# A change to a kernel

A Trainium2 kernel in raw Bass. Each change is traced through the code before it is run; then its result is given, and at the end why.

## The inputs

The reference program's inputs, by name, type and shape:

~~~text
x: float32 [1, 256, 1024]
ctx_4096: float32 [1, 4096, 1024]
L0_xattn_Wq: float32 [1024, 1024]
L0_xattn_bq: float32 [1024]
L0_xattn_Wk: float32 [1024, 1024]
L0_xattn_bk: float32 [1024]
L0_attn_Wq_down: float32 [1024, 128]
L0_attn_Wq_up: float32 [128, 1024]
L0_attn_Wq_rope: float32 [1024, 8192]
L0_attn_Wkv_down: float32 [1024, 128]
L0_attn_Wk_up: float32 [128, 1024]
L0_attn_Wv_up: float32 [128, 1024]
L0_attn_Wk_rope: float32 [1024, 64]
L0_attn_Wo: float32 [1024, 1024]
L0_ffn_W1: float32 [4096, 1024]
L0_ffn_b1: float32 [4096]
L0_ffn_W2: float32 [1024, 4096]
L0_ffn_b2: float32 [1024]
~~~

## The kernel

This version passes the check below. Parts that the changes do not touch are left out, as marked.

~~~python
import math
from contextlib import ExitStack
import concourse.bass as bass
from concourse import mybir
ALU = mybir.AluOpType
ACT = mybir.ActivationFunctionType
AX = mybir.AxisListType
F32 = mybir.dt.float32
F32R = mybir.dt.float32r
BF16 = mybir.dt.bfloat16
F16 = mybir.dt.float16
ds = bass.ds
P = 128
HALF = 512
CH = 4
EPS = 1e-5
MAGIC = 12582912.0
QMAX = 127.0
TINY_SCALE = 1e-8
THRESHOLD = 3.0
ROPE, HEAD, NHEADS, LATENT = 64, 8, 128, 128
GROUP = 4
SLOTS = 3
class Chain:
    def __init__(self, eng, sem, base=0):
        self.eng, self.sem, self.base, self.n = eng, sem, base, 0
    def __call__(self, ins):
        self.n += 1
        ins.then_inc(self.sem, 1)
        self.eng.wait_ge(self.sem, self.base + self.n)
def f32(ap):
    return ap.bitcast(F32)
def product(pe, out, left, right, start, stop):
    (lh, ll), (rh, rl) = left, right
    pe.matmul(out, lh, rh, start=start, stop=False, skip_group_check=True)
    pe.matmul(out, lh, rl, start=False, stop=False, skip_group_check=True)
    return pe.matmul(out, ll, rh, start=False, stop=stop, skip_group_check=True)
def build(nc, x, ctx_in, Wq, bq, Wk, bk, Wqd, Wqu, Wqr, Wkvd, Wku, Wvu, Wkr, Wo, W1, b1, W2, b2, out):
    _, T, D = x.shape
    _, S, _ = ctx_in.shape
    F = W1.shape[0]
    QT, KT = T // P, D // P
    NCTX = S // HALF
    NF = F // P
    NG = NHEADS // GROUP
# ... lines 46 to 60 left out
    with top:
        def sb(scope, name, shape, dt=F32):
            return scope.enter_context(nc.sbuf_tensor(name, shape, dt))
        def sem(name):
            return top.enter_context(nc.semaphore(name))
        bank = [top.enter_context(nc.psum_tensor(f"bank{i}", [P, HALF], F32)) for i in range(8)]
        ring = [sb(top, f"ring{i}", [P, CH * D]) for i in range(2)]
        xr = sb(top, "xr", [P, QT, D])
        ident = sb(top, "ident", [P, P])
        zero = sb(top, "zero", [P, HALF], F32R)
# ... lines 71 to 74 left out
        mv = sb(top, "mv", [P, QT, 2])
        exp_table = sb(top, "exp_table", [P, 1])
        lnv = sb(top, "lnv", [P, 8, QT])
        act_all = sb(top, "act_all", [P, 4, KT, T], F32R)
        act_h = [act_all[:, i, :, :] for i in range(2)]
        act_l = [act_all[:, 2 + i, :, :] for i in range(2)]
# ... lines 81 to 86 left out
        ln_chain, ln_var, ln_sqrt, ln_y = sem("ln_chain"), sem("ln_var"), sem("ln_sqrt"), sem("ln_y")
        out_done = sem("out_done")
        def raw(i, t=CH):
            return ring[i][:, :].rearrange("p (t d) -> p t d", t=t)
# ... lines 91 to 94 left out
        def landed(eng, i, n):
            eng.wait_ge(ring_ready[i], n * 16 + 16)
        USE_WQ, USE_WK, USE_SCORES, USE_ATTEND, USE_ROPE = 0, 1, 2, 6, 10
        NW = NG + 2
        USE_W1 = USE_ROPE + NW // 2
# ... lines 100 to 125 stand in the diff
        def transpose_rows(pe, nat, n, ready, base=0, free=None):
            for t in range(QT):
                pe.wait_ge(ln_y, n * QT + t + 1)
                for k in range(KT):
                    if free is not None and t == 0 and k == KT // 2:
                        free()
                    c = (k % 2) * T + t * P
                    last = pe.transpose(bank[base + k // 2][:, c:c + P], nat[:, t, k * P:(k + 1) * P], ident[:, :])
                    if t == QT - 1 and k % 2:
                        last.then_inc(ready, 1)
        xs = ExitStack()
        with xs:
# ... lines 138 to 162 left out
            def maximum_panel(dve, b, uses, out):
                dve.wait_ge(panel_ready[b], uses * 16 + 16)
                dve.tensor_reduce(out, panel[b][:, :], axis=AX.X, op=ALU.max, apply_absolute_value=True).then_inc(panel_max, 1)
# ... lines 166 to 173 left out
            with nc.Block() as block:
                @block.sync
                def _(sp):
                    for t in range(QT):
                        sp.dma_start(xr[:, t, :], x_t[:, t, :]).then_inc(in_x[t], 16)
# ... lines 179 to 195 left out
                def _(pool):
# ... lines 197 to 199 left out
                    pool.affine_select(out=ident[:, :], in_=ident[:, :], compare_op=ALU.not_equal, fill=1.0,
                                       base=0, pattern=[[-1, P]], channel_multiplier=1).then_inc(consts, 1)
# ... lines 202 to 217 left out
                def _(pe):
                    pe.wait_ge(consts, 3)
                    transpose_rows(pe, ynat, 0, tb_ready)
                    def turn(c, k):
                        u = YT + KT * c + k
                        pe.wait_ge(tb_lo, u - 3)
                        for j in range(CH):
                            last = pe.transpose(bank[u % 4][:, j * P:(j + 1) * P],
                                                raw(c)[:, j, k * P:(k + 1) * P], ident[:, :])
                        last.then_inc(tb_ready, 1)
# ... lines 228 to 277 left out
                    def high(u, dst):
                        act.wait_ge(tb_ready, u + 1)
                        act.activation(dst, bank[u % 4][:, :], ACT.Copy).then_inc(tb_hi, 1)
# ... lines 281 to 397 left out
                    def turn(b, k):
                        for j in range(CH):
                            last = pe.transpose(bank[k % 4][:, j * P:(j + 1) * P],
                                                raw(b)[:, j, k * P:(k + 1) * P], ident[:, :])
                        last.then_inc(sb_ready, 1)
# ... lines 403 to 433 left out
                    def high(b, k, count):
                        act.wait_ge(sb_ready, count)
                        act.activation(WT_h[b][:, k, :], bank[k % 4][:, :], ACT.Copy).then_inc(sb_hi, 1)
                    def step(c, b, ahead):
                        for k in range(KT):
                            if ahead:
                                if k == 0:
                                    act.wait_ge(s_ready, c * 2 + 2)
                                high(1 - b, k, c * KT + (KT + k + 1))
                            if k % 4 == 3:
                                t = k // 4
                                act.wait_ge(s_ready, c * 2 + (2 + t + 1))
                                act.activation(scores[:, t, ds(c * HALF, HALF)], bank[4 + 2 * b + t][:, :],
                                               ACT.Identity, bias=qbk[:, t:t + 1]).then_inc(s_out, 1)
# ... lines 448 to 496 left out
            with at:
# ... lines 498 to 506 left out
                with nc.Block() as block:
# ... lines 508 to 530 left out
                    def _(pe):
                        pe.sem_inc(pt_ready, 2)
                        pe.sem_inc(pv_done, 1)
                        for a in range(4):
                            pe.matmul(bank[4 + a][:, :], zero[:, 0:P], zero[:, :], start=True, stop=False,
                                      skip_group_check=True)
                        def turn(c1, b):
                            pe.wait_ge(p_ready, c1 * 2 + 2)
                            for t in range(CH):
                                for q in range(QT):
                                    last = pe.transpose(bank[2 * b + t // 2][:, (t % 2) * T + q * P:(t % 2) * T + (q + 1) * P],
                                                        prob[b][:, q, t * P:(t + 1) * P], ident[:, :])
                                if t % 2:
                                    last.then_inc(pt_ready, 1)
# ... lines 545 to 573 left out
                    def _(act):
                        def exps(c1, b):
                            for q in range(QT):
                                act.activation(prob[b][:, q, :], scores[:, q, ds(c1 * HALF, HALF)], ACT.Exp,
                                               bias=nbias[:, q:q + 1], scale=float(D) ** -0.5,
                                               accum_out=sums[:, q, ds(c1, 1)]).then_inc(p_ready, 1)
                        def turned(c1, b):
                            for h in range(2):
                                act.wait_ge(pt_ready, c1 * 2 + (2 + h + 1))
                                act.activation(pt_h[b][:, 2 * h:2 * h + 2, :].rearrange("p t q -> p (t q)"),
                                               bank[2 * b + h][:, :], ACT.Copy).then_inc(pt_hi, 1)
                        exps(0, 0)
                        turned(0, 0)
                        def step(c, b, n_next):
                            act.wait_ge(pt_ready, c * 2 + 2)
                            exps(c + 1, 1 - b)
                            act.wait_ge(pv_done, c + 1)
                            high_rows(act, 1 - b, n_next)
                            turned(c + 1, 1 - b)
# ... lines 593 to 598 left out
                    def _(dve):
                        dve.sem_inc(pt_lo, 2)
                        def low_p(c1, b):
                            for h in range(2):
                                dve.wait_ge(pt_hi, c1 * 2 + (h + 1))
                                dve.tensor_tensor(pt_l[b][:, 2 * h:2 * h + 2, :].rearrange("p t q -> p (t q)"),
                                                  bank[2 * b + h][:, :],
                                                  f32(pt_h[b][:, 2 * h:2 * h + 2, :].rearrange("p t q -> p (t q)")),
                                                  ALU.subtract).then_inc(pt_lo, 1)
# ... lines 608 to 623 left out
                        link = Chain(dve, att_chain)
# ... lines 625 to 643 left out
        inl1, mag1 = sb(top, "inl1", [P, KT]), sb(top, "mag1", [P, KT])
        inl2, mag2 = sb(top, "inl2", [P, NF]), sb(top, "mag2", [P, NF])
        colmax1, colmax2 = sb(top, "colmax1", [P, KT]), sb(top, "colmax2", [P, NF])
        sw1, rw1 = sb(top, "sw1", [P, NF]), sb(top, "rw1", [P, NF])
# ... lines 648 to 654 stand in the diff
        oT = onat[:, :, :].rearrange("p t d -> p (t d)").rearrange("p (k q) -> p k q", k=KT)
        ml = ExitStack()
        with ml:
            QBUF = 3
            VW = 32
            V16 = sb(ml, "V16", [P, QT, NHEADS, VW], BF16)
            vrest = onat
# ... lines 662 to 682 left out
            def store_content(sp, u, i):
                tiles = slice(2 * u, 2 * u + 2)
                for s in range(SLOTS):
                    part = con_l if s == 2 - i else con_h
                    sp.dma_start(content_dram[i][tiles, s * P:(s + 1) * P, :].rearrange("t p q -> p t q"),
                                 f32(part[i][:, tiles, :])).then_inc(stored[u], 16)
            w_hi, w_lo = sem("w_hi"), sem("w_lo")
            wo_up, wo_hi, wo_pool, wo_dve = [sem("wo_up0"), sem("wo_up1")], sem("wo_hi"), sem("wo_pool"), sem("wo_dve")
            x2_ready = sem("x2_ready")
# ... lines 692 to 694 left out
            def split_w(pool, g):
# ... lines 696 to 699 left out
                for i in range(2):
                    pool.wait_ge(w_hi, g * 2 + i + 1)
                    pool.tensor_tensor(half_of(l, i), half_of(r, i), f32(half_of(h, i)), ALU.subtract).then_inc(w_lo, 1)
            SHIFT = 10.0 * math.log(2.0)
            filled, cleared, perm = sem("filled"), sem("cleared"), sem("perm")
            with ExitStack() as pr, nc.Block() as block:
# ... lines 706 to 712 left out
                def _(sp):
# ... lines 714 to 716 left out
                    for b in range(QBUF):
                        sp.dma_start(f32(kmix[0:ROPE, b * GROUP:(b + 1) * GROUP, :]),
                                     f32(krope[0:ROPE, 1, :]).unsqueeze(1).to_broadcast([ROPE, GROUP, T])).then_inc(k_spread, 16)
# ... lines 720 to 834 left out
            o_staged, o_norm = sem("o_staged"), sem("o_norm")
# ... lines 836 to 838 left out
            RSQRT = float(HEAD + ROPE) ** -0.5
# ... lines 840 to 892 left out
            with ExitStack() as hd:
# ... lines 894 to 1161 left out
                def heads_vector(dve, link):
                    def maxima(g, h):
                        if valid(g):
                            dve.wait_ge(mx_ready, g * GROUP + h + 1)
                            dve.tensor_reduce(nmax[g % 2][:, :, h:h + 1], bank[3 + h % 2][:, :].rearrange("p (t k) -> p t k", t=QT),
                                              axis=AX.X, op=ALU.max, negate=True).then_inc(nm_ready, 1)
# ... lines 1168 to 1176 left out
                    def low_p(g, h):
                        if valid(g):
                            dve.wait_ge(p_hi, g * GROUP + h + 1)
                            dve.tensor_tensor(pl[g % 2][:, h, :, :].rearrange("p k q -> p (k q)"), bank[5 + h % 2][:, :],
                                              ph[g % 2][:, h, :, :].rearrange("p k q -> p (k q)"), ALU.subtract).then_inc(p_lo, 1)
                    def maximum_w1(n):
                        dve.wait_ge(w1_ready, (n - LATE) * 16 + 16)
                        dve.tensor_reduce(am1[:, n:n + 1], w1p[:, :], axis=AX.X, op=ALU.max,
                                          apply_absolute_value=True).then_inc(w1_max, 1)
# ... lines 1186 to 1216 left out
                    dve.tensor_tensor(WO_l[KT - 1], wo_raw(KT - 1), f32(WO_h[KT - 1]), ALU.subtract).then_inc(wo_dve, 1)
# ... lines 1218 to 1224 left out
                def heads_gpsimd(pool):
                    def values():
                        for kt in range(QT):
                            for h in range(2):
# ... lines 1229 to 1231 left out
                                pool.tensor_tensor(value_part(kt, h, 2), r, value_part(kt, h, 1), ALU.subtract).then_inc(val_ready, 1)
# ... lines 1233 to 1239 left out
                    for k in (4, 5, 6):
                        pool.wait_ge(wo_hi, k - 3)
                        pool.wait_ge(st_ready, FREE_LOW[k] * GROUP)
                        pool.tensor_tensor(WO_l[k], wo_raw(k), f32(WO_h[k]), ALU.subtract).then_inc(wo_pool, 1)
# ... lines 1244 to 1258 stand in the diff
            hp_ready, h_scaled, hm, ab_ready, r_max = (sem(n) for n in ("hp_ready", "h_scaled", "hm", "ab_ready", "r_max"))
            NW1 = NF // CH
            EARLY = 2
            W_AFTER = [[k for k in (EARLY + 2 * p, EARLY + 2 * p + 1) if k < KT] for p in range(KT // 2)]
            TILES_AT = ((), (0,), (), (1,), (), (2,), (), (3,))
            TILES_AT_FIRST = ((), (), (), (), (0, 1), (2,), (3,), ())
            TILES_AT_LAST = ((), (0,), (), (), (1,), (), (2,), (3,))
            MAXIMA_AT_LAST = ((), (0,), (1,), (2, 3))
            SCALE_AT = ((), (), (0,), (1,), (2,), (3,), (), ())
            SCALE_AT_FIRST = ((), (0,), (1,), (2, 3), (), (), (), ())
            def turn_rowmax(pe, src):
                for t in range(QT):
# ... lines 1271 to 1283 stand in the diff
            def copy_inverse(dve, link, n):
                dve.wait_ge(row_spread, n + 1)
                link(dve.tensor_copy(rsx[:, :], bank[5][:, 0:T]))
            def copy_factor(act, n, dst):
                act.wait_ge(row_spread, n + 1)
                act.activation(dst[:, :], bank[4][:, T:2 * T], ACT.Copy).then_inc(sx_copied, 1)
# ... lines 1290 to 1293 left out
            y_chain, y_bias, y_turned, y_out = sem("y_chain"), sem("y_bias"), sem("y_turned"), sem("y_out")
# ... lines 1295 to 1302 left out
            def ffn2_sync(sp):
# ... lines 1304 to 1307 left out
                for t in range(QT):
                    sp.wait_ge(y_out, QT + t + 1)
                    sp.dma_start(out_t[:, t, :], xr[:, t, :]).then_inc(out_done, 16)
                sp.wait_ge(out_done, QT * 16)
            def ffn2_tensor(pe):
                pe.sem_inc(j_done, KT)
                pe.sem_inc(j_ready, KT)
# ... lines 1315 to 1322 left out
                pe.wait_ge(sx_copied, 2)
# ... lines 1324 to 1328 left out
                pe.wait_ge(t_ready, (NW1 + 2) * CH)
                def turn(c1, b, k):
                    pe.wait_ge(j_rnd, c1 * KT + (k + 1))
                    for j in range(CH):
                        last = pe.transpose(bank[k % 4][:, j * P:(j + 1) * P], raw(b)[:, j, k * P:(k + 1) * P], ident[:, :])
                    last.then_inc(j_ready, 1)
# ... lines 1335 to 1370 left out
            def ffn2_scalar(act):
                def scale_rows(c1, b, n, j):
                    if j == 0:
                        landed(act, b, n)
                    act.activation(raw(b)[:, j, :], raw(b)[:, j, :], ACT.Copy,
                                   scale=rw2[:, CH * b + j:CH * b + j + 1]).then_inc(t2_ready, 1)
                def high(c1, k):
                    act.wait_ge(j_rnd, c1 * KT + (4 + k + 1))
                    act.wait_ge(j_done, c1 * KT + (k + 1))
                    act.activation(V_h[:, k, :], rnd[k % 4][:, :], ACT.Copy).then_inc(j_hi, 1)
# ... lines 1381 to 1425 left out
            def ffn2_vector(dve):
                dve.sem_inc(j_rnd, 4 + KT)
                link = Chain(dve, q2_chain)
# ... lines 1429 to 1442 left out
                def rounded(c1, k, nq):
                    dve.wait_ge(j_ready, c1 * KT + (k + 1))
                    dve.wait_ge(j_lo, c1 * KT + (k + 1))
                    m = mag2[:, ds(nq * KT + k, 1)]
                    dve.tensor_scalar(rnd[k % 4][:, :], bank[k % 4][:, :], m, m, ALU.add, ALU.subtract).then_inc(j_rnd, 1)
# ... lines 1448 to 1454 left out
                def step(c, b, nq, ahead, more, first=False):
                    for k in range(KT):
                        if k < KT - LAG:
                            if not first:
                                rounded(c, k + LAG, nq)
                        elif ahead:
                            rounded(c + 1, k + LAG - KT, nq + b)
                        if more and b == 0:
                            scaled(nq * KT + (KT + k))
                            codes(nq * KT + (KT + k))
                        elif more:
                            low_h(nq * KT + (KT + k))
# ... lines 1467 to 1473 left out
                dve.wait_ge(sx_copied, 2)
                for b in range(2):
                    dve.wait_ge(j_done, (NCH - 1 + b) * KT + KT)
                    for r in range(CH * b, CH * b + CH):
                        dve.scalar_tensor_tensor(out=yo[:, r, :], in0=bank[4 + r // 2][:, (r % 2) * T:(r % 2 + 1) * T],
                                                 scalar=sw2[:, r:r + 1], in1=sx2[:, :],
                                                 op0=ALU.mult, op1=ALU.mult).then_inc(y_chain, 1)
                for h in range(2):
                    dve.wait_ge(y_turned, h + 1)
                    for t in range(QT):
                        v = xr[:, t, :].rearrange("q (p r) -> q r p", r=KT)[:, 4 * h:4 * h + 4, :]
                        dve.tensor_tensor(v, bank[2 * t + h][:, :].rearrange("q (r p) -> q r p", p=P), v,
                                          ALU.add).then_inc(y_out, 1)
            with nc.Block() as block:
                @block.sync
                def _(sp):
# ... lines 1490 to 1501 left out
                    for b in range(2):
                        sp.wait_ge(hb_ready, KT * (NW1 - 1 + b))
                        load(sp, b, raw(b), w2_t[:, CH * b:CH * b + CH, 0:D])
# ... lines 1505 to 1507 left out
                def _(pe):
                    heads_tensor(pe)
                    pe.sem_inc(hp_ready, CH)
                    def turn(c1, b, k):
                        pe.wait_ge(b_ready, c1 * KT + (k + 1))
                        for j in range(CH):
# ... lines 1514 to 1537 stand in the diff
                            if slot in TURN_AT:
                                if slot == 0:
                                    pe.wait_ge(t_ready, c * CH + 2 * CH)
                                turn(c + 1, 1 - b, TURN_AT.index(slot))
                            if part == 0:
                                pe.wait_ge(h_scaled, c * CH + (j + 1))
# ... lines 1544 to 1568 stand in the diff
                        step(i * 2 + 2, 0)
                    step(NW1 - 1, 1)
                    ffn2_tensor(pe)
                @block.scalar
                def _(act):
                    def scale_rows(b, n, j, inverse):
                        if j == 0:
                            landed(act, b, n)
                        act.activation(raw(b)[:, j, :], raw(b)[:, j, :], ACT.Copy, scale=inverse).then_inc(t_ready, 1)
                    def high(c1, b, k):
                        act.wait_ge(b_ready, c1 * KT + (4 + k + 1))
                        act.activation(W_h[b][:, k, :], rnd[k % 4][:, :], ACT.Copy).then_inc(b_hi, 1)
                    def biased(c, b, j):
                        act.wait_ge(h_scaled, c * CH + (CH + j + 1))
                        n = c * CH + j
                        tile = hT[:, ds(n, 1), :].rearrange("p a q -> p (a q)")
                        act.activation(absh[:, b, j, :], tile, ACT.Abs, bias=b1c[:, ds(n, 1)]).then_inc(ab_ready, 1)
                        act.activation(tile, tile, ACT.Identity, bias=b1c[:, ds(n, 1)])
                    def step(c, b, n2, inverse, first=False, tiles=TILES_AT):
                        act.wait_ge(hp_ready, c * CH + CH)
                        for k in range(KT):
                            high(c + 1, 1 - b, k)
                            for j in (SCALE_AT_FIRST if first else SCALE_AT)[k]:
                                scale_rows(b, n2, j, inverse(j))
                            for j in tiles[k]:
# ... lines 1594 to 1630 stand in the diff
                    with act.Fori(0, NW1 // 2 - 2) as i:
                        step(i * 2 + 1, 1, i + (USE_W1 + 1), w1_rows(i * 2 + 3))
                        step(i * 2 + 2, 0, i + (USE_W1 + 2), w1_rows(i * 2 + 4))
                    step(NW1 - 3, 1, USE_W1 + NW1 // 2 - 1, w1_rows(NW1 - 1))
                    step(NW1 - 2, 0, USE_W2, w2_rows(0))
                    step(NW1 - 1, 1, USE_W2, w2_rows(1), tiles=TILES_AT_LAST)
                    ffn2_scalar(act)
                @block.gpsimd
                def _(pool):
                    heads_gpsimd(pool)
                    pool.sem_inc(b_lo, 4)
                    def low(c1, b, k):
# ... lines 1643 to 1650 stand in the diff
                        for b in (1, 0):
                            for k in range(KT):
                                low(i * 2 + (2 - b), b, k)
                    ffn2_gpsimd(pool)
                @block.vector
                def _(dve):
                    link = Chain(dve, q1_chain)
                    heads_vector(dve, link)
                    dve.sem_inc(b_ready, 4)
                    dve.sem_inc(h_scaled, CH)
                    def rounded(c1, k, mag):
                        dve.wait_ge(hb_ready, c1 * KT + (k + 1))
                        dve.wait_ge(b_lo, c1 * KT + (k + 1))
                        m = mag[:, k:k + 1]
                        dve.tensor_scalar(rnd[k % 4][:, :], bank[k % 4][:, :], m, m, ALU.add, ALU.subtract).then_inc(b_ready, 1)
                    def columns(c0, b, j0, count, base):
                        dve.wait_ge(ab_ready, c0 * CH + (j0 + count))
                        link = Chain(dve, hm, base)
                        n = ds(c0 * CH + j0, count)
                        link(dve.tensor_reduce(colmax2[:, n], absh[:, b, j0:j0 + count, :], axis=AX.X, op=ALU.max))
                        link(dve.tensor_scalar(inl2[:, n], colmax2[:, n], THRESHOLD, None, ALU.is_le))
                        dve.tensor_scalar_mul(mag2[:, n], inl2[:, n], MAGIC).then_inc(hm, 1)
                    def rows(c0, b, j):
                        n = c0 * CH + j
# ... lines 1675 to 1681 stand in the diff
                                columns(prev, 1 - b, 0, CH, prev * 3)
                            if prev is not None and k == 1:
                                dve.wait_ge(hm, prev * 3 + 2)
                            if prev is not None and k in (1, 2, 3, 4):
# ... lines 1686 to 1694 stand in the diff
                                    dve.wait_ge(hm, c * 3 + 3 * own + 2)
                                    rows(c, b, own)
                    link(dve.tensor_reduce(rowmax2[:, :], am2[:, :].rearrange("p (r c) -> p r c", c=CH), axis=AX.X, op=ALU.max))
                    link(dve.tensor_scalar(sw2[:, :], rowmax2[:, :], 1.0 / QMAX, TINY_SCALE, ALU.mult, ALU.max))
                    link(dve.reciprocal(rw2[:, :], sw2[:, :]))
                    def add_heads(q, h):
# ... lines 1701 to 1770 stand in the diff
                    step(NW1 - 1, 1, NW1 - 2, mag2, tiles=TILES_AT_LAST, end=True)
                    ffn2_vector(dve)
_INS = ["x", "ctx_4096", "L0_xattn_Wq", "L0_xattn_bq", "L0_xattn_Wk", "L0_xattn_bk", "L0_attn_Wq_down", "L0_attn_Wq_up",
        "L0_attn_Wq_rope", "L0_attn_Wkv_down", "L0_attn_Wk_up", "L0_attn_Wv_up", "L0_attn_Wk_rope", "L0_attn_Wo",
# ... lines 1775 to 1792 left out
~~~

## The check

Each version is built for the chip and then run in the instruction-level simulator with its race detector on. The run must end, and the outputs must be finite and agree with the reference within bounds. A version can fail by a data race, a semaphore race, a deadlock, NaN or inf, wrong values, a read of memory that it has not written, or a refusal by the build. The simulator fills memory that was never written with NaN and refuses most reads of bytes that still belong to an earlier tile.

## Change 1, to the kernel above

~~~diff
--- before.py
+++ after.py
@@ -100,26 +100,25 @@
         USE_W2 = USE_W1 + 4
         def load_exp(act, value):
             act.activation(exp_table[:, :], value, ACT.Exp)
-        LN_LINKS = 8
+        LN_LINKS = 7
         def layernorm_stats(dve, n, t):
             link = Chain(dve, ln_chain, (n * QT + t) * LN_LINKS)
             for j in range(2):
                 link(dve.bn_stats(stats[:, t, j, :], xr[:, t, j * HALF:(j + 1) * HALF]))
             link(dve.bn_aggr(mv[:, t, :], stats[:, t, :, :]))
             dve.tensor_scalar_add(lnv[:, 0, t:t + 1], mv[:, t, 1:2], EPS).then_inc(ln_var, 1)
+            link(dve.tensor_scalar(lnv[:, 3, t:t + 1], mv[:, t, 1:2], EPS, -0.5, ALU.add, ALU.mult))
         def layernorm_root(act, n, t):
             act.wait_ge(ln_var, n * QT + t + 1)
             act.activation(lnv[:, 1, t:t + 1], lnv[:, 0, t:t + 1], ACT.Sqrt).then_inc(ln_sqrt, 1)
         def layernorm_factor(dve, n, t):
-            link = Chain(dve, ln_chain, (n * QT + t) * LN_LINKS + 3)
-            var, root, r, rr, w, v, rstd = (lnv[:, i, t:t + 1] for i in range(7))
+            link = Chain(dve, ln_chain, (n * QT + t) * LN_LINKS + 4)
+            root, r, half_var, w = (lnv[:, i, t:t + 1] for i in range(1, 5))
+            rstd = lnv[:, 6, t:t + 1]
             dve.wait_ge(ln_sqrt, n * QT + t + 1)
             link(dve.reciprocal(r, root))
-            link(dve.tensor_tensor(rr, r, r, ALU.mult))
-            dve.wait_ge(ln_var, n * QT + t + 1)
-            link(dve.tensor_tensor(w, rr, var, ALU.mult))
-            link(dve.tensor_scalar(v, w, -0.5, 1.5, ALU.mult, ALU.add))
-            link(dve.tensor_tensor(rstd, v, r, ALU.mult))
+            link(dve.scalar_tensor_tensor(out=w, in0=r, scalar=r, in1=half_var, op0=ALU.mult, op1=ALU.mult))
+            link(dve.scalar_tensor_tensor(out=rstd, in0=w, scalar=1.5, in1=r, op0=ALU.add, op1=ALU.mult))
         def layernorm_rows(dve, n, t, ynat):
             dve.tensor_scalar(ynat[:, t, :], xr[:, t, :], mv[:, t, 0:1], lnv[:, 6, t:t + 1],
                               ALU.subtract, ALU.mult).then_inc(ln_y, 1)
@@ -648,7 +647,7 @@
         sw2, rw2, rowmax2 = (sb(top, n, [P, KT]) for n in ("sw2", "rw2", "rowmax2"))
         sx2 = sb(top, "sx2", [P, T])
         rows_q = sb(top, "rows_q", [P, 4, T])
-        sx1, rsx, rowmax = (rows_q[:, i, :] for i in range(3))
+        sx1, rsx = (rows_q[:, i, :] for i in range(2))
         stage = [sb(top, f"stage{i}", [P, T]) for i in range(2)]
         rowc = sb(top, "rowc", [P, 3, QT])
         onat = sb(top, "onat", [P, QT, D])
@@ -1244,15 +1243,25 @@
         ff = ExitStack()
         with ff:
             hT = sb(ff, "hT", [P, NF, T])
-            yT, absy = hT[:, 0:KT, :], hT[:, KT:2 * KT, :]
+            yT, ym = hT[:, 0:KT, :], hT[:, KT:2 * KT, :]
             runmax, absh = sb(ff, "runmax", [P, T]), sb(ff, "absh", [P, 2, CH, T])
             rnd = [sb(ff, f"rnd{i}", [P, HALF]) for i in range(4)]
             W_all = sb(ff, "W_all", [P, 4, KT, HALF], F32R)
             W_h, W_l = ([W_all[:, 2 * b + i, :, :] for b in range(2)] for i in range(2))
             x2_done = sem("x2_done")
-            y3_ready, y3_out, q1_chain, ab1, q1_b, q1_hi, q1_lo = (
-                sem(n) for n in ("y3_ready", "y3_out", "q1_chain", "ab1", "q1_b", "q1_hi", "q1_lo"))
-            q1_scaled, y_inl, y_max = (sem(n) for n in ("q1_scaled", "y_inl", "y_max"))
+            y3_ready, q1_chain, q1_b, q1_hi, q1_lo = (
+                sem(n) for n in ("y3_ready", "q1_chain", "q1_b", "q1_hi", "q1_lo"))
+            ln_shift, y_act, y_dve = sem("ln_shift"), sem("y_act"), sem("y_dve")
+            y_inl, y_masked, y_masked7, m_ready = (sem(n) for n in ("y_inl", "y_masked", "y_masked7", "m_ready"))
+            ys_act, ys_pool, ys_ready, t_first = (sem(n) for n in ("ys_act", "ys_pool", "ys_ready", "t_first"))
+            rowm = sb(ff, "rowm", [P, 2, QT])
+            COLS = [slice(h * HALF, (h + 1) * HALF) for h in range(2)]
+            def shift_row(t):
+                return lnv[:, 5, t:t + 1]
+            def acc_first(j):
+                return bank[6 + j // 2][:, (j % 2) * T:(j % 2 + 1) * T]
+            def acc(j):
+                return bank[4 + j][:, 0:T]
             row_turned, row_factor, row_spread, sx_copied = (
                 sem(n) for n in ("row_turned", "row_factor", "row_spread", "sx_copied"))
             t_ready, hb_ready, b_ready, b_hi, b_lo = (sem(n) for n in ("t_ready", "hb_ready", "b_ready", "b_hi", "b_lo"))
@@ -1271,13 +1280,13 @@
                     last = pe.transpose(bank[4][:, t * P:(t + 1) * P], src[:, t * P:(t + 1) * P], ident[:, :])
                 last.then_inc(row_turned, 1)
             def row_factors(dve, link, n):
-                dve.wait_ge(row_turned, n + 1)
+                dve.wait_ge(row_turned, n)
                 link(dve.tensor_reduce(rowc[:, 0, :], bank[4][:, 0:T].rearrange("p (t k) -> p t k", t=QT), axis=AX.X, op=ALU.max))
                 link(dve.tensor_scalar(rowc[:, 1, :], rowc[:, 0, :], 1.0 / QMAX, TINY_SCALE, ALU.mult, ALU.max))
                 dve.reciprocal(rowc[:, 2, :], rowc[:, 1, :]).then_inc(row_factor, 1)
             def spread_factors(pe, n):
                 pe.wait_ge(row_factor, n + 1)
-                for i, out in enumerate((bank[4][:, T:2 * T], bank[5][:, 0:T])):
+                for i, out in enumerate((bank[4][:, T:2 * T], bank[5][:, 0:T])[:n + 1]):
                     for t in range(QT):
                         last = pe.transpose(out[:, t * P:(t + 1) * P], rowc[:, 1 + i, t:t + 1].to_broadcast([P, P]), ident[:, :])
                 last.then_inc(row_spread, 1)
@@ -1514,24 +1523,79 @@
                             last = pe.transpose(bank[k % 4][:, j * P:(j + 1) * P], raw(b)[:, j, k * P:(k + 1) * P], ident[:, :])
                         last.then_inc(hb_ready, 1)
                     TURN_AT = (0, 1, 3, 4, 6, 7, 9, 10)
+                    def y_turned():
+                        pe.wait_ge(o_staged, NG)
+                        for t in range(QT):
+                            for k in range(KT):
+                                if k % 4 == 0 and t == 0:
+                                    pe.wait_ge(y_act, k // 4 + 1)
+                                elif k == 0:
+                                    pe.wait_ge(y_dve, 1)
+                                elif k == 4:
+                                    pe.wait_ge(y_act, 3)
+                                c = (k % 2) * T + t * P
+                                last = pe.transpose(bank[4 + k // 2][:, c:c + P], onat[:, t, k * P:(k + 1) * P], ident[:, :])
+                                if t == QT - 1 and k % 2:
+                                    last.then_inc(y3_ready, 1)
+                            if t == 0:
+                                pe.wait_ge(t_first, CH)
+                                pe.wait_ge(x2_done, 2)
+                                for k in range(EARLY):
+                                    turn(0, 0, k)
+                    def masked_rows():
+                        for h in range(2):
+                            pe.wait_ge(y_masked, 4 + 2 * h)
+                            if h:
+                                pe.wait_ge(y_masked7, 2)
+                            for t in range(QT):
+                                for k in range(4):
+                                    last = pe.transpose(bank[4 + 2 * h + t][:, k * P:(k + 1) * P],
+                                                        ym[:, 4 * h + k, t * P:(t + 1) * P], ident[:, :])
+                                last.then_inc(m_ready, 1)
+                    def y_scaled():
+                        pe.wait_ge(row_factor, 1)
+                        for a in (6, 7):
+                            pe.matmul(bank[a][:, :], zero[:, 0:P], zero[:, :], start=True, stop=False, skip_group_check=True)
+                        for k in range(KT):
+                            if k % 4 == 0:
+                                pe.wait_ge(ys_act, k // 4 + 1)
+                                pe.wait_ge(ys_pool, k // 4 + 1)
+                            for t in range(QT):
+                                c = (k % 2) * T + t * P
+                                last = pe.transpose(bank[2 + k // 2][:, c:c + P], onat[:, t, k * P:(k + 1) * P], ident[:, :])
+                            if k % 2:
+                                last.then_inc(ys_ready, 1)
                     def first_step():
+                        pe.wait_ge(q1_b, 2)
+                        turn(0, 0, 2)
                         for k in range(KT):
                             pe.wait_ge(b_lo, 4 + k + 1)
                             pe.wait_ge(q1_lo, k + 1)
                             for j in range(CH):
-                                last = product(pe, bank[4 + j][:, 0:T],
+                                last = product(pe, acc_first(j),
                                                (W_h[0][:, k, j * P:(j + 1) * P], W_l[0][:, k, j * P:(j + 1) * P]),
-                                               (act_h[0][:, k, :], act_l[0][:, k, :]), k == 0, k == KT - 1)
+                                               (act_h[0][:, k, :], act_l[0][:, k, :]), False, k == KT - 1)
                                 if k == KT - 1:
                                     last.then_inc(hp_ready, 1)
-                            if k < 2:
-                                turn(0, 0, KT - 2 + k)
+                            if k == 0:
+                                pe.wait_ge(q1_b, 4)
+                                turn(0, 0, 3)
+                                turn(0, 0, 4)
+                            elif k == 1:
+                                turn(0, 0, 5)
+                                turn(0, 0, 6)
+                            elif k == 2:
+                                turn(0, 0, 7)
+                                pe.wait_ge(t_first, 2 * CH)
+                                turn(1, 1, 0)
                             else:
-                                if k == 2:
-                                    pe.wait_ge(t_ready, 2 * CH)
                                 turn(1, 1, k - 2)
+                            if k == KT - 2:
+                                pe.wait_ge(q1_b, 6)
+                                spread_factors(pe, 0)
                         for k in (KT - 2, KT - 1):
                             turn(1, 1, k)
+                        pe.wait_ge(sx_copied, 1)
                     def step(c, b):
                         for slot in range(4 * CH):
                             j, part = slot // 4, slot % 4
@@ -1544,25 +1608,14 @@
                             for kk in (2 * part, 2 * part + 1):
                                 if j == 0:
                                     pe.wait_ge(b_lo, c * KT + (4 + kk + 1))
-                                last = product(pe, bank[4 + j][:, 0:T],
+                                last = product(pe, acc(j),
                                                (W_h[b][:, kk, j * P:(j + 1) * P], W_l[b][:, kk, j * P:(j + 1) * P]),
                                                (act_h[0][:, kk, :], act_l[0][:, kk, :]), kk == 0, kk == KT - 1)
                             if part == 3:
                                 last.then_inc(hp_ready, 1)
-                    pe.wait_ge(t_ready, CH)
-                    for k in range(4):
-                        if k % 2 == 0:
-                            pe.wait_ge(x2_done, k + 2)
-                        turn(0, 0, k)
-                    pe.wait_ge(o_staged, NG)
-                    transpose_rows(pe, onat, 2, y3_ready, base=4)
-                    pe.wait_ge(y_max, KT)
-                    pe.wait_ge(y3_out, KT // 2)
-                    turn_rowmax(pe, rowmax)
-                    turn(0, 0, 4)
-                    spread_factors(pe, 0)
-                    turn(0, 0, 5)
-                    pe.wait_ge(sx_copied, 1)
+                    y_turned()
+                    masked_rows()
+                    y_scaled()
                     first_step()
                     with pe.Fori(0, NW1 // 2 - 1) as i:
                         step(i * 2 + 1, 1)
@@ -1594,37 +1647,41 @@
                                 if j == 0 and not first:
                                     act.wait_ge(r_max, c * CH - (CH - 1))
                                 biased(c, b, j)
+                    act.sem_inc(t_ready, 2 * CH)
                     heads_scalar(act)
-                    act.wait_ge(q1_chain, 2)
-                    for j in range(CH):
-                        scale_rows(0, USE_W1, j, rw1[:, j:j + 1])
+                    act.activation(exp_table[:, :], ident[:, 0:1], ACT.Sqrt)
+                    def y_row(t, h):
+                        act.wait_ge(ln_shift, t + 1)
+                        act.activation(onat[:, t, COLS[h]], xr[:, t, COLS[h]], ACT.Identity, scale=lnv[:, 6, t:t + 1],
+                                       bias=shift_row(t)).then_inc(y_act, 1)
                     layernorm_root(act, 2, 0)
+                    for h in range(2):
+                        y_row(0, h)
                     layernorm_root(act, 2, 1)
-                    for j in (0, 1):
-                        scale_rows(1, USE_W1, j, rw1[:, CH + j:CH + j + 1])
-                    for kk in range(KT // 2):
-                        act.wait_ge(y3_ready, kk + 1)
-                        pair = slice(2 * kk, 2 * kk + 2)
-                        act.activation(absy[:, pair, :].rearrange("p k q -> p (k q)"), bank[4 + kk][:, :], ACT.Abs).then_inc(ab1, 1)
-                    for kk in range(KT // 2):
-                        pair = slice(2 * kk, 2 * kk + 2)
-                        act.activation(yT[:, pair, :].rearrange("p k q -> p (k q)"), bank[4 + kk][:, :], ACT.Copy).then_inc(y3_out, 1)
-                    for j in (2, 3):
-                        scale_rows(1, USE_W1, j, rw1[:, CH + j:CH + j + 1])
-                    act.wait_ge(x2_ready, 2 * QT)
-                    for k in range(EARLY):
-                        high(0, 0, k)
+                    y_row(1, 1)
+                    for kk in range(KT // 2 - 1):
+                        act.wait_ge(y_inl, kk + 1)
+                        for i in range(2):
+                            k = 2 * kk + i
+                            act.activation(ym[:, k, :], bank[4 + kk][:, i * T:(i + 1) * T], ACT.Copy,
+                                           scale=inl1[:, k:k + 1]).then_inc(y_masked, 1)
+                    act.wait_ge(row_factor, 1)
+                    for h in range(2):
+                        act.activation(onat[:, 0, COLS[h]], onat[:, 0, COLS[h]], ACT.Copy,
+                                       scale=rowc[:, 2, 0:1]).then_inc(ys_act, 1)
                     def high_y(p):
                         for k in (2 * p, 2 * p + 1):
                             act.wait_ge(q1_b, k + 1)
                             act.activation(act_h[0][:, k, :], yT[:, k, :], ACT.Copy).then_inc(q1_hi, 1)
-                    copy_factor(act, 0, sx1)
+                    for k in range(EARLY):
+                        high(0, 0, k)
                     high_y(0)
                     for p in range(KT // 2):
                         if p < KT // 2 - 1:
                             high_y(p + 1)
                         for k in W_AFTER[p]:
                             high(0, 0, k)
+                    copy_factor(act, 0, sx1)
                     w1_rows = lambda c2: lambda j: rw1[:, ds(c2 * CH + j, 1)]
                     w2_rows = lambda b: lambda j: rw2[:, CH * b + j:CH * b + j + 1]
                     step(0, 0, USE_W1 + 1, w1_rows(2), first=True, tiles=TILES_AT_FIRST)
@@ -1643,8 +1700,18 @@
                         pool.wait_ge(b_hi, c1 * KT + (k + 1))
                         pool.tensor_tensor(W_l[b][:, k, :], rnd[k % 4][:, :], f32(W_h[b][:, k, :]),
                                            ALU.subtract).then_inc(b_lo, 1)
+                    pool.wait_ge(q1_chain, 2)
+                    for b in range(2):
+                        landed(pool, b, USE_W1)
+                        for j in range(CH):
+                            pool.tensor_scalar(raw(b)[:, j, :], raw(b)[:, j, :], rw1[:, CH * b + j:CH * b + j + 1], None,
+                                               ALU.mult).then_inc(t_first, 1)
                     pool.wait_ge(x2_ready, 2 * QT)
                     pool.memset(runmax[:, :], 0.0).then_inc(r_max, 1)
+                    pool.wait_ge(row_factor, 1)
+                    for h in range(2):
+                        pool.tensor_scalar(onat[:, 1, COLS[h]], onat[:, 1, COLS[h]], rowc[:, 2, 1:2], None,
+                                           ALU.mult).then_inc(ys_pool, 1)
                     for k in range(KT):
                         low(0, 0, k)
                     with pool.Fori(0, NW1 // 2) as i:
@@ -1675,7 +1742,7 @@
                         dve.wait_ge(r_max, n + 1)
                         dve.scalar_tensor_tensor(out=runmax[:, :], in0=absh[:, b, j, :], scalar=inl2[:, ds(n, 1)], in1=runmax[:, :],
                                                  op0=ALU.mult, op1=ALU.max).then_inc(r_max, 1)
-                    def step(c, b, prev, mag, tiles=TILES_AT, end=False):
+                    def step(c, b, prev, mag, tiles=TILES_AT, first=False, end=False):
                         for k in range(KT):
                             rounded(c + 1, k, mag)
                             if prev is not None and k == 0:
@@ -1686,9 +1753,10 @@
                                 rows(prev, 1 - b, k - 1)
                             for j in tiles[k]:
                                 n = c * CH + j
-                                dve.wait_ge(hp_ready, c * CH + (CH + j + 1))
+                                dve.wait_ge(hp_ready, c * CH + (CH + (j // 2 * 2 + 2 if first else j + 1)))
                                 dve.scalar_tensor_tensor(out=hT[:, ds(n, 1), :].rearrange("p a q -> p (a q)"),
-                                                         in0=bank[4 + j][:, 0:T], scalar=sw1[:, ds(n, 1)], in1=sx1[:, :],
+                                                         in0=acc_first(j) if first else acc(j),
+                                                         scalar=sw1[:, ds(n, 1)], in1=sx1[:, :],
                                                          op0=ALU.mult, op1=ALU.mult).then_inc(h_scaled, 1)
                                 for own in MAXIMA_AT_LAST[j] if end else ():
                                     columns(c, b, own, 1, c * 3 + 3 * own)
@@ -1701,70 +1769,69 @@
                         dve.wait_ge(x2_ready, 2 * q + h + 1)
                         c = slice(h * HALF, (h + 1) * HALF)
                         dve.tensor_tensor(xr[:, q, c], bank[2 * q + h][:, :], xr[:, q, c], ALU.add).then_inc(x2_done, 1)
+                    def shift(t):
+                        dve.scalar_tensor_tensor(out=shift_row(t), in0=mv[:, t, 0:1], scalar=-1.0, in1=lnv[:, 6, t:t + 1],
+                                                 op0=ALU.mult, op1=ALU.mult).then_inc(ln_shift, 1)
                     for h in range(2):
                         add_heads(0, h)
                     dve.wait_ge(x2_done, 2)
                     layernorm_stats(dve, 2, 0)
                     add_heads(1, 0)
                     layernorm_factor(dve, 2, 0)
-                    layernorm_rows(dve, 2, 0, onat)
+                    shift(0)
                     add_heads(1, 1)
                     dve.wait_ge(x2_done, 4)
                     layernorm_stats(dve, 2, 1)
                     layernorm_factor(dve, 2, 1)
-                    layernorm_rows(dve, 2, 1, onat)
+                    shift(1)
+                    dve.tensor_scalar(onat[:, 1, COLS[0]], xr[:, 1, COLS[0]], mv[:, 1, 0:1], lnv[:, 6, 1:2],
+                                      ALU.subtract, ALU.mult).then_inc(y_dve, 1)
                     def columns_y(kk):
-                        dve.wait_ge(ab1, kk + 1)
+                        dve.wait_ge(y3_ready, kk + 1)
                         pair = slice(2 * kk, 2 * kk + 2)
-                        link(dve.tensor_reduce(colmax1[:, pair], absy[:, pair, :], axis=AX.X, op=ALU.max))
+                        link(dve.tensor_reduce(colmax1[:, pair], bank[4 + kk][:, :].rearrange("p (k q) -> p k q", k=2),
+                                               axis=AX.X, op=ALU.max, apply_absolute_value=True))
                         dve.tensor_scalar(inl1[:, pair], colmax1[:, pair], THRESHOLD, None, ALU.is_le).then_inc(y_inl, 1)
-                    def rows_y(kk):
-                        dve.wait_ge(y_inl, kk + 1)
-                        for k in (2 * kk, 2 * kk + 1):
-                            if k == 0:
-                                dve.tensor_scalar_mul(rowmax[:, :], absy[:, 0, :], inl1[:, 0:1]).then_inc(y_max, 1)
-                                continue
-                            dve.wait_ge(y_max, k)
-                            dve.scalar_tensor_tensor(out=rowmax[:, :], in0=absy[:, k, :], scalar=inl1[:, k:k + 1], in1=rowmax[:, :],
-                                                     op0=ALU.mult, op1=ALU.max).then_inc(y_max, 1)
+                    def row_maximum(h, t):
+                        dve.wait_ge(m_ready, 2 * h + t + 1)
+                        link(dve.tensor_reduce(rowm[:, h, t:t + 1], bank[4 + 2 * h + t][:, :], axis=AX.X, op=ALU.max,
+                                               apply_absolute_value=True))
                     for kk in range(KT // 2):
                         columns_y(kk)
-                        if kk:
-                            rows_y(kk - 1)
                     dve.wait_ge(y_inl, KT // 2)
+                    for k in (KT - 2, KT - 1):
+                        dve.tensor_scalar_mul(ym[:, k, :], bank[7][:, (k % 2) * T:(k % 2 + 1) * T],
+                                              inl1[:, k:k + 1]).then_inc(y_masked7, 1)
                     link(dve.tensor_scalar_mul(mag1[:, :], inl1[:, :], MAGIC))
-                    rows_y(KT // 2 - 1)
-                    rounded(0, 0, mag1)
-                    row_factors(dve, link, 0)
-                    for k in range(1, EARLY):
-                        rounded(0, k, mag1)
-                    copy_inverse(dve, link, 0)
-                    def scaled_y(p):
-                        pair = slice(2 * p, 2 * p + 2)
-                        dve.tensor_tensor(yT[:, pair, :], yT[:, pair, :], rsx[:, :].unsqueeze(1).to_broadcast([P, 2, T]),
-                                          ALU.mult).then_inc(q1_scaled, 1)
+                    for h in range(2):
+                        for t in range(QT):
+                            row_maximum(h, t)
+                    link(dve.tensor_tensor(rowc[:, 0, :], rowm[:, 0, :], rowm[:, 1, :], ALU.max))
+                    link(dve.tensor_scalar(rowc[:, 1, :], rowc[:, 0, :], 1.0 / QMAX, TINY_SCALE, ALU.mult, ALU.max))
+                    dve.reciprocal(rowc[:, 2, :], rowc[:, 1, :]).then_inc(row_factor, 1)
                     def codes_y(p):
-                        dve.wait_ge(q1_scaled, p + 1)
-                        for k in (2 * p, 2 * p + 1):
-                            dve.tensor_scalar(yT[:, k, :], yT[:, k, :], mag1[:, k:k + 1], mag1[:, k:k + 1],
-                                              ALU.add, ALU.subtract).then_inc(q1_b, 1)
+                        dve.wait_ge(ys_ready, p + 1)
+                        for i in range(2):
+                            k = 2 * p + i
+                            dve.tensor_scalar(yT[:, k, :], bank[2 + p][:, i * T:(i + 1) * T], mag1[:, k:k + 1],
+                                              mag1[:, k:k + 1], ALU.add, ALU.subtract).then_inc(q1_b, 1)
                     def low_y(p):
                         for k in (2 * p, 2 * p + 1):
                             dve.wait_ge(q1_hi, k + 1)
                             dve.tensor_tensor(act_l[0][:, k, :], yT[:, k, :], f32(act_h[0][:, k, :]), ALU.subtract).then_inc(q1_lo, 1)
-                    dve.wait_ge(y3_out, KT // 2)
-                    scaled_y(0)
+                    for k in range(EARLY):
+                        rounded(0, k, mag1)
                     codes_y(0)
-                    for p in range(KT // 2):
-                        if p + 1 < KT // 2:
-                            scaled_y(p + 1)
+                    low_y(0)
+                    codes_y(1)
+                    for p in range(1, KT // 2):
+                        rounded(0, 2 * p, mag1)
                         low_y(p)
+                        rounded(0, 2 * p + 1, mag1)
                         if p + 1 < KT // 2:
                             codes_y(p + 1)
-                        for k in W_AFTER[p]:
-                            rounded(0, k, mag1)
                     dve.wait_ge(sx_copied, 1)
-                    step(0, 0, None, mag1, tiles=TILES_AT_FIRST)
+                    step(0, 0, None, mag1, tiles=TILES_AT_FIRST, first=True)
                     with dve.Fori(0, NW1 // 2 - 1) as i:
                         step(i * 2 + 1, 1, i * 2, mag1)
                         step(i * 2 + 2, 0, i * 2 + 1, mag1)
~~~

### Trace

1. The hunks in order.
- LN: `LN_LINKS` goes 8→7, `lnv` row 3 gets −0.5(var+EPS), and the factor uses two fused ops.
- `rowmax` goes; `rows_q[:, 0:2]` stays.
- The `absy` view becomes `ym`. New semaphores are `ln_shift`, `y_act`, `y_dve`, `y_masked`, `y_masked7`, `m_ready`, `ys_act`, `ys_pool`, `ys_ready` and `t_first`. `rowm`, `acc_first` (banks 6, 7) and `acc` (banks 4 to 7) are new.
- `row_factors` waits `row_turned` n; `spread_factors` writes n+1 outputs.
- PE: `y_turned`, `masked_rows`, `y_scaled` and a new `first_step` with `spread_factors(pe, 0)` inside it.
- ACT: `t_ready` is seeded with 8; it runs `y_row`, masking and row scaling; `copy_factor` moves later.
- Pool: first row scaling of W1 (`t_first`), then scaling of `onat[:, 1]`.
- DVE: `first` flag, `shift`, `row_maximum`, and a new order of `rounded`, `codes_y` and `low_y`.

2. LN chain. Stats make 2 + 1 + 1 = 4 links and the factor makes 3, so 7 in all with base +4. Slices `range(1, 5)` give root=1, r=2, half_var=3, w=4; rstd=6 and shift=5, inside 8 rows. (r·r·(−0.5v)+1.5)·r is the same Newton step. Each consumer follows a link wait, so this closes.

3. Does ACT read a finished `xr` and rstd in `y_row`? `ln_shift` t+1 comes from `shift(t)`, behind the factor's link waits and `dve.wait_ge(x2_done, 2)` or 4. ACT runs root(0), rows of t=0, root(1). DVE issues `shift(0)` without needing root(1), so no cycle arises there.

4. `y_turned`: t=0 waits `y_act` 1 at k=0 and 2 at k=4; t=1 waits `y_dve` 1 at k=0 and `y_act` 3 at k=4. Every column half of `onat` has its writer covered. The two early turns write banks 0 and 1 after `x2_done` 2, and read `raw(0)` after `t_first` 4.

5. Banks 4 to 7 in masking. ACT reads banks 4, 5, 6 after `y_inl` kk+1, and DVE itself reads bank 7. `masked_rows` waits `y_masked` 4 before overwriting banks 4 and 5, and 6 plus `y_masked7` 2 before banks 6 and 7. ACT makes 6 masked increments, DVE makes 2. The reads are thus finished before PE writes.

6. `y_scaled`: `row_factor` 1 follows all four `row_maximum` links, so banks 4 to 7 are free, and the heads sums in banks 2 and 3 were consumed at `x2_done` 4. Zero matmuls with `start=True` set the bits of banks 6 and 7, so products with start False accumulate onto zero, as the Trainium skill's PSUM page states for set bits. Two accumulators per bank do not clear each other. DVE waits an even `hp_ready` when `first`, so PE has left that bank before DVE reads it.

7. `onat` scaling: ACT takes t=0, Pool t=1, both after `row_factor` 1, which follows `y3_ready` 4, so the PE reads are over. `ys_act` and `ys_pool` reach 1 and 2, matching k=0 and k=4.

8. Counts of `b_ready`, with KT=8 (eight `TURN_AT` entries, banks `4 + k // 2`). DVE seeds it with `dve.sem_inc(b_ready, 4)`, and each `rounded` adds 1. Before `step`, DVE calls `rounded(0, 0..1)`, then 2 and 3 at p=1, 4 and 5 at p=2, 6 and 7 at p=3: eight calls. The most it can hold before `step(0, ...)` is 4 + 8 = 12.

9. First trips of `first_step`.
- `q1_b` 2, then turn(0,0,2) needs `b_ready` 3.
- k=0: `b_lo` 5 and `q1_lo` 1 come from `rounded(0,0)` and `low_y(0)`. Then `q1_b` 4 from `codes_y(1)`; turns 3 and 4 need 4 and 5.
- k=1: turns 5 and 6 need 6 and 7; `rounded(0,2)` supplies 7 since `hb_ready` is already 3.
- k=2: turn 7 needs 8, supplied by `rounded(0,3)`; turn(1,1,0) needs 8+1 = 9, supplied by `rounded(0,4)`.

10. Middle trips. k=3: turn(1,1,1) needs 10, from `rounded(0,5)`. k=4: turn(1,1,2) needs 11, from `rounded(0,6)`. k=5: turn(1,1,3) needs 12, from `rounded(0,7)` after `low_y(3)`. ACT supplies `q1_hi` 8 through `high_y(3)`, which needs only `q1_b` 8. All move.

11. Trip k=6. Products need `b_lo` 11 and `q1_lo` 7, both reachable. Then the else branch `turn(1, 1, k - 2)` is turn(1,1,4), whose first line `pe.wait_ge(b_ready, c1 * KT + (k + 1))` waits for 8 + 5 = 13. The 13th increment can only be `rounded(1, 0, mag)`, first line of `step(0, 0, ...)`. Is DVE free to reach it? The line before is `dve.wait_ge(sx_copied, 1)`.

12. Who raises `sx_copied` to 1? `copy_factor(act, 0, sx1)`, which begins `act.wait_ge(row_spread, n + 1)`, that is 1. `row_spread` 1 comes from `spread_factors(pe, 0)`. In `first_step` that call stands under `if k == KT - 2:`, after the turn of the same trip. PE sits at turn(1,1,4) and never reaches it.

13. The cycle: PE waits `b_ready` 13 (has 12); DVE waits `sx_copied` 1 (has 0); ACT waits `row_spread` 1 (has 0); PE owns that increment. Pool cannot help: it has finished `low(0,0,7)` and its next low needs `b_hi` from ACT. ACT's seeding affects `t_ready` only. The removed code issued `spread_factors(pe, 0)` and waited `sx_copied` before `first_step`, so its turn(1,1,4) had DVE already past that wait.

14. Remaining places: `row_factors` for n=1 waits `row_turned` 1, right because the first `turn_rowmax` call is gone. `t_ready` 8 + 4 = 12 matches step 1. Bank 4 would be spread after `q1_b` 6, after `codes_y(2)` read it. Some loads and heads lines are left out; none is needed for the cycle.

15. Weighing: the accesses before k=6 are ordered by quoted waits, with no race or value fault found. The cycle occurs on every schedule. The forecast is that the kernel hangs in `first_step` at k=6.

Verdict before the run: it deadlocks (chance of passing: 3 in 100).

### Result

The version deadlocked.

~~~text
DeadlockException: Deadlock detected!
simulate(): machine quiescent with 15 timeline(s) still parked — deadlock:
  Core 0: ACT waits for PE, PE waits for DVE, DVE waits for ACT.
  The program has branches, so an instruction said to be still to come may never run.
  Core 0: ACT is stuck at I-10577 (Activation, kernel.py:1298): row_spread (Sem223) is 0 and must be >= 1. PE I-7855 (Matmult, kernel.py:1291) would add 1, but comes 6 instructions after I-7848, where PE is stuck; 1 more instruction would add to it.
  Core 0: PE is stuck at I-7848 (Matmult, kernel.py:1523): b_ready (Sem227) is 12 and must be >= 13. DVE I-12892 (TensorScalarPtr, kernel.py:1732) would add 1, but comes 1 instruction after I-12891, where DVE is stuck; 31 more instructions would add to it.
  Core 0: DVE is stuck at I-12891 (EventSemaphore, just before kernel.py:1732): sx_copied (S
~~~

## Trying a fix

Steps 11 to 13 found it: PE holds at `b_ready` 12 of 13 in `turn(1, 1, 4)`, DVE at `sx_copied`, ACT at `row_spread` 0 of 1. A repair can issue `spread_factors(pe, 0)` before that turn, yet after `q1_b` 6 frees bank 4.

~~~diff
--- before.py
+++ after.py
@@ -1590,8 +1590,8 @@
                                 turn(1, 1, 0)
                             else:
+                                if k == KT - 2:
+                                    pe.wait_ge(q1_b, 6)
+                                    spread_factors(pe, 0)
                                 turn(1, 1, k - 2)
-                            if k == KT - 2:
-                                pe.wait_ge(q1_b, 6)
-                                spread_factors(pe, 0)
                         for k in (KT - 2, KT - 1):
                             turn(1, 1, k)
~~~

At k=6 the products already need `q1_lo` 7, which follows `codes_y(2)` on DVE, so `q1_b` 6 adds no new dependency. ACT then copies the factor, DVE passes `sx_copied` 1, and `rounded(1, 0)` finds `hb_ready` 9 and `b_lo` 9 and supplies `b_ready` 13. `rounded(1, 1)` to `rounded(1, 3)` supply 14 to 16 for the last turns. The remaining risk is a race or value fault in code that the hang kept from running. Chance of passing: 85 in 100.

The patched version passed the check.

The run ends and its values agree, so the ring is gone; the patched version was not run on a chip. The patch cures the fault. `pe.wait_ge(q1_b, 6)` adds no order, because the products at k=6 already need `q1_lo` 7. It gives up nothing, because `turn(1, 1, 4)` could never issue ahead of the spread. The same two lines could also stand at k=5, where `q1_lo` 6 already follows `codes_y(2)`.

## Why change 1 failed

The rule that decides the case comes from the code: an engine's stream cannot pass its own unmet wait. An increment placed behind a wait must therefore not be needed, through other engines, by what that wait counts.

Before the change `spread_factors(pe, 0)` and `pe.wait_ge(sx_copied, 1)` stood ahead of `first_step()`, which protected these turns. A chip would hang too, since the debugging page of the Trainium skill names unsatisfiable semaphore waits as a cause of hangs.

The trace in hindsight. The forecast rests on the true cause. Steps 8, 11, 12 and 13 decided it, and they hold. Step 14 left loads and heads lines unseen; the failing run got past the heads to k=6, and the patched version ran through to the end. The trace named no second fault, and the check of the patched version reported none, with the same bank sharing and LN arithmetic as in the change.

To carry over. When a producer call is moved later in one engine's stream, count the semaphore values its stream must already have met there, and check that none depends on a consumer of that same call.
